# A change to a kernel

A Trainium2 kernel in raw Bass. Each change is traced through the code before it is run; then its result is given, and at the end why.

## The inputs

From the reference program:

~~~python
kernel_name = 'mk_metaformer_d1_conv_nchw128_r4_4e395d'
_drawn_inputs = setup_inputs
def setup_inputs(seed: int=0):
    np.random.seed(seed)
    _w = jnp.asarray
    def _rec_inputs():
        import jax
        import jax.numpy as jnp
        _gk = jax.random.key(seed)
        x = -7.109e-05 + 0.9999 * jax.random.normal(jax.random.fold_in(_gk, 1), (8, 32, 64, 64), jnp.float32)
        return x
    x = _rec_inputs()
    def _L0_conv_setup():
        import jax, jax.numpy as jnp
        import numpy as np
        HEADS = 4
        WS = 8
        EPS = 1e-06
        key = jax.random.key(seed)
        k1, k2, k3 = jax.random.split(key, 3)
        B, C, H, W = (8, 32, 64, 64)
        x = jax.random.normal(k1, (B, C, H, W), dtype=jnp.float32)
        norm_w = jnp.ones((C,), dtype=jnp.float32)
        norm_b = jnp.zeros((C,), dtype=jnp.float32)
        qkv_w = jax.random.normal(k2, (3 * C, C), dtype=jnp.float32) * C ** (-0.5)
        qkv_b = jnp.zeros((3 * C,), dtype=jnp.float32)
        proj_w = jax.random.normal(k3, (C, C), dtype=jnp.float32) * C ** (-0.5)
        proj_b = jnp.zeros((C,), dtype=jnp.float32)
        return {'x': x, 'norm_w': norm_w, 'norm_b': norm_b, 'qkv_w': qkv_w, 'qkv_b': qkv_b, 'proj_w': proj_w, 'proj_b': proj_b}
    _L0_conv_all = _L0_conv_setup()
    _L0_conv_in = {k: v for k, v in _L0_conv_all.items() if k in ('norm_w', 'norm_b', 'qkv_w', 'qkv_b', 'proj_w', 'proj_b')}
    del _L0_conv_all
    def _L0_ffn_setup():
        import jax, jax.numpy as jnp
        import numpy as np
        B, N, D, C, E, K = (8, 2048, 32, 32, 8, 2)
        key = jax.random.key(seed)
        k0, k1, k2 = jax.random.split(key, 3)
        x = jax.random.normal(k0, (B, N, D), dtype=jnp.float32)
        router_w = jax.random.normal(k1, (D, E), dtype=jnp.float32) * 0.05
        router_b = jnp.zeros((E,), dtype=jnp.float32)
        expert_w = jax.random.normal(k2, (E, D, C), dtype=jnp.float32) * (1.0 / np.sqrt(D))
        expert_b = jnp.zeros((E, C), dtype=jnp.float32)
        return {'x': x, 'router_w': router_w, 'router_b': router_b, 'expert_w': expert_w, 'expert_b': expert_b}
    _L0_ffn_all = _L0_ffn_setup()
    _L0_ffn_in = {k: v for k, v in _L0_ffn_all.items() if k in ('router_w', 'router_b', 'expert_w', 'expert_b')}
    del _L0_ffn_all
    return {'x': x, 'L0_conv_norm_w': _L0_conv_in['norm_w'], 'L0_conv_norm_b': _L0_conv_in['norm_b'], 'L0_conv_qkv_w': _L0_conv_in['qkv_w'], 'L0_conv_qkv_b': _L0_conv_in['qkv_b'], 'L0_conv_proj_w': _L0_conv_in['proj_w'], 'L0_conv_proj_b': _L0_conv_in['proj_b'], 'L0_ffn_router_w': _L0_ffn_in['router_w'], 'L0_ffn_router_b': _L0_ffn_in['router_b'], 'L0_ffn_expert_w': _L0_ffn_in['expert_w'], 'L0_ffn_expert_b': _L0_ffn_in['expert_b']}
def setup_inputs(seed=0):
    import zlib
    import numpy as np
    out = dict(_drawn_inputs(seed))
    spreads = {'L0_conv_norm_w': (1.0, 0.2),
     'L0_conv_norm_b': (0.0, 0.1),
     'L0_conv_qkv_b': (0.0, 0.1),
     'L0_conv_proj_b': (0.0, 0.1),
     'L0_ffn_router_b': (0.0, 0.1),
     'L0_ffn_expert_b': (0.0, 0.1)}
    factors = {}
    for name, (base, spread) in spreads.items():
        noise = np.random.default_rng([zlib.crc32(name.encode()), seed]).standard_normal(out[name].shape)
        drawn = base * np.exp(spread * noise) if base else spread * noise
        out[name] = jnp.asarray(drawn.astype(out[name].dtype))
    for name, factor in factors.items():
        out[name] = (out[name] * factor).astype(out[name].dtype)
    return out
~~~

## The kernel

This version passes the check below. Parts that the changes do not touch are left out, as marked.

~~~python
from contextlib import ExitStack
import concourse.bass as bass
from concourse import mybir
B, C, H, W = 8, 32, 64, 64
HEADS, WS, E = 4, 8, 8
D = C // HEADS
TOK = WS * WS
NW = W // WS
P = 128
IMG = P // C
GROUPS = B // IMG
CHUNK = WS * W
BANDS = H // WS
CHUNKS = GROUPS * BANDS
QUAD = 4
QUADS = CHUNKS // QUAD
PAIRS = IMG // 2
HALVES = HEADS // 2
SPLITS = 3
SCALE = float(D) ** -0.5
# ... lines 21 to 31 stand in the diff
ALU = mybir.AluOpType
ACT = mybir.ActivationFunctionType
AX = mybir.AxisListType
def metaformer_block(nc, io):
    x_v = io["x"].rearrange("(g b) c y x -> g (b c) (y x)", b=IMG)
    out_v = io["out"].rearrange("(g b) c (n y) x -> (b c) g n (y x)", b=IMG, y=WS)
    with ExitStack() as ctx:
        def sb(name, shape, dt=F32):
            return ctx.enter_context(nc.sbuf_tensor(name, shape, dt))
        def sem(name):
            return ctx.enter_context(nc.semaphore(name))
        stage = sb("stage", [P, CHUNKS * CHUNK])
# ... lines 44 to 56 stand in the diff
        squares = sb("squares", [P, QUAD, CHUNK])
        probs = sb("probs", [P, 4, CHUNK])
        scaled = [(shifted if k < IMG else probs)[:, k % IMG, :] for k in range(2 * IMG)]
        std = sb("std", [P, PIECE])
        rstd = sb("rstd", [P, PIECE])
        rstd_first = sb("rstd_first", [P, QUADS, PIECE])
        stats = sb("stats", [P, CHUNKS, 6])
# ... lines 64 to 70 left out
        neg_max = sb("neg_max", [P, 4, 2 * PAIRS * HEADS])
        gate_copy = [q_sb, k_sb]
        o_tok = sb("o_tok", [P, 2, 16, 32])
        o_rden = sb("o_rden", [P, 2, 32])
        o_norm = sb("o_norm", [P, 2, 8, 32])
# ... lines 76 to 82 left out
        const, at = {}, 0
        for n, dims in WEIGHTS:
            cols = dims[0] * (dims[1] if len(dims) > 1 else 1)
            const[n] = weights[:, at:at + cols]
            if len(dims) > 1:
                const[n] = const[n].rearrange("p (a n) -> p a n", a=dims[0])
            at += cols
            if n == "c_eps":
                first_cols = at
        gate_in = out_sb[:, :, :].rearrange("p u n -> p (u n)")
        gate_sel = sb("gate_sel_sb", [P, 2 * IMG * P], BF16)
        qb_scaled = sb("qb_scaled", [P, 1])
        proj_bias = sb("proj_bias", [P, 1])
# ... lines 96 to 103 stand in the diff
        fold = sb("fold", [P, P])
        last_rows = sb("last_rows", [P, 1])
        psum = ctx.enter_context(nc.psum_tensor("psum", [P, 8, 512], F32))
        bank = [psum[:, i, :] for i in range(8)]
        SHARED, OUT_BANK, TURN_BANKS = 0, 1, (6, 7)
        score_banks = psum[:, 2:6, :]
        x_loaded = [sem(f"x_loaded{q}") for q in range(QUADS)]
        x_start_loaded = sem("x_start_loaded")
        first_loaded = sem("first_loaded")
        weights_loaded = sem("weights_loaded")
        gate_in_loaded = sem("gate_in_loaded")
        filled = sem("filled")
        x_win_ready = sem("x_win_ready")
# ... lines 117 to 119 left out
        ln1, ln2 = norm_sems("ln1"), norm_sems("ln2")
# ... lines 121 to 129 left out
        const_step = sem("const_step")
# ... lines 131 to 140 left out
        score_ps = sem("score_ps")
        max_done = sem("max_done")
# ... lines 143 to 147 left out
        o_recip = sem("o_recip")
        o_normed = sem("o_normed")
        o_back = sem("o_back")
        proj_ps = sem("proj_ps")
        x2_done = sem("x2_done")
        logits_ps = sem("logits_ps")
        gate_step = sem("gate_step")
# ... lines 155 to 161 stand in the diff
        pool_scaled = sem("pool_scaled")
        y_step = sem("y_step")
        summed = sem("summed")
        stored = sem("stored")
# ... lines 166 to 180 stand in the diff
                sp.dma_start(stage[:, q * QUAD * CHUNK + skip:(q + 1) * QUAD * CHUNK],
                             x_v[q // per, :, (q % per) * QUAD * CHUNK + skip:(q % per + 1) * QUAD * CHUNK]
                             ).then_inc(x_loaded[q], 16)
            def move_gates(ats):
                for j, at in enumerate(ats):
# ... lines 186 to 214 stand in the diff
            pool.sem_inc(pool_scaled, PS)
            for t in (mean_flat[:, :], ident_pad[:, :], bias_sel[:, :, :, :].rearrange("p e i c -> p (e i c)")):
                pool.memset(t, 0.0).then_inc(zeroed, 1)
            pool.memset(v_flat, 0.0).then_inc(filled, 1)
            pool.wait_ge(filled, 1)
            for b in range(2):
                pool.memset(v_cols[b * 64:b * 64 + 64, :, :, b, 1, :].rearrange("p u g d -> p (u g) d"),
                            1.0).then_inc(filled, 1)
                pool.wait_ge(filled, 2 + b)
            pool.wait_ge(x_start_loaded, 16)
            for q in range(QUADS):
                pool.wait_ge(x_loaded[q], 16)
                with pool.Fori(q * QUAD, (q + 1) * QUAD) as c:
                    pool.tensor_copy(
                        x_win[:, bass.ds(c * CHUNK, CHUNK)].rearrange("p (win y x) -> p win y x", win=NW, y=WS),
# ... lines 230 to 245 stand in the diff
                                   ALU.mult).then_inc(pool_scaled, 1)
            def store(quad, half, j):
                c = quad * (2 * QUAD) + (half * QUAD + j)
                pool.wait_ge(summed, c + (1 + SUM))
                pool.dma_start(out_v[:, bass.ds(quad, 1), half * QUAD + j, :].rearrange("p a n -> p (a n)"),
                               out_sb[:, j % 2, :]).then_inc(stored, 16)
# ... lines 252 to 263 stand in the diff
                        scale(i * 2 + u, j, 0)
                        if j >= 1:
                            store(i, u, j - 1)
                        scale(i * 2 + u, j, 1)
                        if j >= 1:
# ... lines 269 to 276 stand in the diff
            return slice(0, CHUNK) if half is None else slice(half * CHUNK // 2, (half + 1) * CHUNK // 2)
        def centre(pe, sems, quad, j, source, half=None, banks=(0, 1)):
            c = quad * QUAD + j
            if half != 1:
                pe.wait_ge(sems["squared"], c + (1 + XC - len(banks)))
            one = nc.tensor.matmul(bank[banks[j % len(banks)]][:, cols(half)], const["c_centre"][:, :], source(c, half),
                                   start=True, stop=True)
            if half != 0:
                one.then_inc(sems["centred_ps"], 1)
        def variances(pe, sems, quad, at=2, pieces=range(PIECES)):
            if pieces[0] == 0:
                pe.wait_ge(sems["std_ready"], quad + ONE)
                pe.wait_ge(sems["squared"], quad * QUAD + (QUAD + XC))
            for r in pieces:
                for j in range(QUAD):
                    last = nc.tensor.matmul(bank[at][32 * j:32 * j + 32, 0:PIECE], mean_pieces[r],
                                            squares[:, j, r * PIECE:r * PIECE + PIECE],
                                            start=(r == 0), stop=(r == PIECES - 1), skip_group_check=True)
            if pieces[-1] == PIECES - 1:
                last.then_inc(sems["var_ps"], 1)
        def spread(pe, sems, quad, js, banks, source, pieces=range(PIECES)):
            if pieces[0] == 0:
                pe.wait_ge(sems["rstd_ready"], quad + (1 + ONE))
                pe.wait_ge(sems["normed"], quad * QUAD + (js[-1] + 1 + NORMED - len(banks)))
# ... lines 301 to 307 left out
        def square(act, sems, quad, j, target, banks=(0, 1)):
            c = quad * QUAD + j
            centred = bank[banks[j % len(banks)]]
            act.wait_ge(sems["centred_ps"], c + 1)
            nc.scalar.activation(target[:, bass.ds(c * CHUNK, CHUNK)], centred[:, :], ACT.Copy)
            if j == 0:
                act.wait_ge(sems["var_ps"], quad + ONE)
            nc.scalar.activation(squares[:, j, :], centred[:, :], ACT.Square).then_inc(sems["squared"], 1)
        def deviations(act, sems, quad, eps, at=2):
            act.wait_ge(sems["var_ps"], quad + (1 + ONE))
            act.wait_ge(sems["rstd_ready"], quad + ONE)
            nc.scalar.activation(std[:, :], bank[at][:, 0:PIECE], ACT.Sqrt, bias=eps).then_inc(sems["std_ready"], 1)
        def reciprocals(dve, sems, quad):
            dve.wait_ge(sems["std_ready"], quad + (1 + ONE))
            dve.wait_ge(sems["rstd_ps"], quad * QUAD + ONE)
            nc.vector.reciprocal(rstd[:, :], std[:, :]).then_inc(sems["rstd_ready"], 1)
        def normalise(dve, sems, quad, j, target, banks):
            c = quad * QUAD + j
            at = bass.ds(c * CHUNK, CHUNK)
            dve.wait_ge(sems["rstd_ps"], c + (1 + ONE))
            nc.vector.tensor_tensor(target[:, at], target[:, at], bank[banks[j % len(banks)]][:, :],
                                    ALU.mult).then_inc(sems["normed"], 1)
# ... lines 330 to 333 left out
        def _(pe):
            for s, k in ((proj_ps, ONE), (ln1["var_ps"], ONE), (ln2["var_ps"], ONE),
                         (ln1["rstd_ps"], ONE), (ln2["rstd_ps"], ONE)):
                pe.sem_inc(s, k)
            pe.sem_inc(y_step, Y)
            pe.sem_inc(turned_ps, TURNED)
# ... lines 340 to 342 left out
            def constants(pe):
                pe.wait_ge(const_step, 2)
                for r in range(PIECES):
                    last = nc.tensor.matmul(bank[3 + r // 4][:, r % 4 * P:r % 4 * P + P],
                                            ident_pad[:, PIECES - r:PIECES - r + P], spread_one[:, :],
                                            start=True, stop=True)
                last.then_inc(spread_ps, 1)
            def fold_experts(pe):
                pe.wait_ge(const_step, 7)
                nc.tensor.matmul(bank[7][:, 2 * C:4 * C], fold[:, :], const["c_we"].rearrange("p a n -> p (a n)"),
                                 start=True, stop=False, skip_group_check=True)
                for eh in range(2):
                    nc.tensor.matmul(bank[7][:, (2 + eh) * C:(3 + eh) * C],
                                     bias_sel[:, eh, :, :].rearrange("p i c -> p (i c)"), const["c_eb"][:, 0, 0:C],
                                     start=False, stop=(eh == 1), skip_group_check=True)
            def spread_first(quad, pieces=range(PIECES)):
                spread(pe, ln1, quad, range(QUAD), LN1_BANKS, rstd_first[:, quad, :], pieces)
            for q in range(2):
# ... lines 361 to 374 stand in the diff
                for j in range(QUAD):
                    centre(pe, ln1, q, j, natural)
                    spread_first(q - 2, range(2 * j, 2 * j + 2))
                variances(pe, ln1, q)
            fold_experts(pe)
            nc.tensor.matmul(bank[7][:, 0:1], const["c_wp"][:, :], const["c_vb"][:, :],
# ... lines 381 to 390 left out
            def values(m):
                pe.wait_ge(k_done, m + 1)
                for w in range(NW):
                    for hl in range(2):
                        last = nc.tensor.matmul(bank[SHARED][64 * hl:64 * hl + 64, w * 64:w * 64 + 64],
                                                x_cur[:, w * TOK:w * TOK + TOK], const["c_wv"][:, hl, :],
                                                start=True, stop=True)
                last.then_inc(v_ps, 1)
            def scores(m, u, hf):
# ... lines 400 to 403 left out
                for pp in range(2):
                    for par in range(2):
                        win = hf * 4 + pp * 2 + par
                        for b in range(IMG):
                            rows = slice(C * b, C * b + C)
                            last = nc.tensor.matmul(score_banks[64 * par:64 * par + 64, b, pp * 256:pp * 256 + 256],
                                                    q_two[rows, u, win * TOK:win * TOK + TOK],
                                                    k_head[rows, u, :, win * TOK:win * TOK + TOK], start=True, stop=True)
                last.then_inc(score_ps, 1)
            def turn(n, v):
# ... lines 414 to 444 stand in the diff
                nc.tensor.matmul(bank[at][:, :], const["c_wp"][:, :], o_chan[:, :],
                                 start=True, stop=True).then_inc(proj_ps, 1)
            def tokens(c, half):
                at = cols(half)
                return act_all[:, bass.ds(c * CHUNK + at.start, at.stop - at.start)]
            def chunk(m, u, first=False, final=False):
                before = (m - 1, 1 - u)
                for hf in range(2):
# ... lines 453 to 465 left out
                    elif hf == 0:
                        pe.wait_ge(x2_done, CHUNKS - 2 + X2)
                        pe.wait_ge(v_done, CHUNKS * 2)
# ... lines 469 to 484 left out
                    if hf == 1 and not first:
                        if final:
                            pe.wait_ge(ln2["std_ready"], 1 + ONE)
# ... lines 488 to 514 left out
            def router(quad, half=None):
                if half != 1:
                    pe.wait_ge(ln2["normed"], quad * QUAD + (QUAD + NORMED))
                    pe.wait_ge(ln2["std_ready"], quad + (1 + ONE))
# ... lines 519 to 521 left out
                    one = nc.tensor.matmul(bank[2][32 * j:32 * j + 32, at], const["c_router"][:, 0, 0:C],
                                           t_norm[:, start + at.start:start + at.stop], start=True, stop=True)
                if half != 0:
                    one.then_inc(logits_ps, 1)
# ... lines 526 to 539 left out
            def experts(quad, j, eh):
# ... lines 541 to 544 left out
                for b in range(IMG):
                    last = nc.tensor.matmul(bank[6 + j % 2][32 * b:32 * b + 32, :], experts_sb[:, eh, :],
                                            scaled[eh * IMG + b], start=(eh == 0), stop=(eh == 1),
                                            skip_group_check=True)
                last.then_inc(y_step, 1)
            def next_norm(quad, at):
                if at < 2 * QUAD:
                    centre(pe, ln2, quad, at // 2, tokens, half=at % 2)
                if at in (8, 9):
                    if at == 8:
                        pe.wait_ge(gate_step, (quad - 1) * GATE_OPS + (1 + ONE))
# ... lines 556 to 576 left out
            pe.wait_ge(x2_done, CHUNKS - 1 + X2)
            for j in range(QUAD):
                centre(pe, ln2, 1, j, tokens)
            pe.wait_ge(gate_step, 1 + ONE)
# ... lines 581 to 584 left out
            pe.wait_ge(x2_done, CHUNKS + X2)
            for q in range(QUADS - 2):
                mixture(q, norm_next=True)
            mixture(QUADS - 2, enter=True)
            mixture(QUADS - 1)
        @block.scalar
        def _(act):
            for sems in (ln1, ln2):
# ... lines 593 to 598 stand in the diff
            act.wait_ge(first_loaded, 16)
            nc.scalar.activation(std[:, 0:3], const["c_eps"][:, :], ACT.Sqrt)
            def first_norm(quad):
                for j in range(QUAD):
                    square(act, ln1, quad, j, act_all)
                deviations(act, ln1, quad, const["c_eps"][:, 0:1])
# ... lines 605 to 620 left out
            def copy_keys(m):
                act.wait_ge(k_ps, m + 1)
                act.wait_ge(k_masks, m)
                nc.scalar.activation(k_sb[:, :], bank[0][:, :], ACT.Identity,
                                     bias=const["c_kb"][:, 0:1]).then_inc(k_done, 1)
            def mask_keys(m, u, h):
                if h == 0:
                    act.wait_ge(k_done, m + 1)
                one = nc.scalar.activation(k_head[:, u, h, :], k_sb[:, :], ACT.Copy,
                                           scale=const["c_masks"][:, IMG + h:IMG + h + 1])
                if h == HEADS - 1:
                    one.then_inc(k_masks, 1)
# ... lines 633 to 638 left out
            def exps(n, w):
                act.wait_ge(turned_ps, n * NW + (w + 1 + TURNED))
                nc.scalar.activation(probs[:, w % 4, :], bank[TURN_BANKS[w % 2]][:, :], ACT.Exp).then_inc(exp_done, 1)
            def chunk(m, u, first=False, final=False):
                for hf in range(2):
# ... lines 644 to 660 left out
                    if hf == 0:
                        if final:
                            square(act, ln2, 0, 1, t_norm, banks=(SHARED,))
                        else:
                            copy_keys(m + 1)
# ... lines 666 to 678 stand in the diff
            act.wait_ge(x_win_ready, CHUNKS)
            copy_queries(0, 0)
            copy_keys(0)
            for h in range(HEADS):
                mask_keys(0, 0, h)
            act.wait_ge(filled, 3)
# ... lines 685 to 697 left out
            def gate_exps(quad):
                act.wait_ge(gate_step, quad * GATE_OPS + (10 + ONE))
                nc.scalar.activation(small[:, 5, :], small[:, 4, :], ACT.Exp).then_inc(gate_exp, 1)
            def gate_logits(quad):
                act.wait_ge(logits_ps, quad + 1)
                nc.scalar.activation(logit, bank[2][:, :], ACT.Identity, bias=const["c_rb"][:, 0:1]
                                     ).then_inc(gate_step, 1)
            def gate_copies(quad, step, first=False):
                act.wait_ge(gate_step, quad * GATE_OPS + (step + ONE))
# ... lines 707 to 713 left out
                one.then_inc(gate_step, 1)
            def copy_gates(quad, j, i):
                c = quad * QUAD + j
# ... lines 717 to 728 stand in the diff
                        if norm_next and (j, i) == (1, 0):
                            deviations(act, ln2, quad + 2, const["c_eps"][:, 1:2])
                        if gate_next and (j, i) == (1, 0):
# ... lines 732 to 734 left out
                                gate_copies(quad + 1, step)
            gate_logits(0)
            layer_norm(1)
# ... lines 738 to 744 stand in the diff
        @block.vector
        def _(dve):
            for s, k in ((ln1["normed"], NORMED), (ln2["normed"], NORMED), (x2_done, X2),
                         (scaled_done, SC), (summed, SUM), (gate_step, ONE),
                         (ln1["rstd_ready"], ONE), (ln2["rstd_ready"], ONE)):
                dve.sem_inc(s, k)
            def statistics(c):
                dve.wait_ge(ln1["normed"], c + (1 + NORMED))
                nc.vector.bn_stats(stats[:, bass.ds(c, 1), :].rearrange("p a s -> p (a s)"),
                                   act_all[:, bass.ds(c * CHUNK, CHUNK)]).then_inc(stats_done, 1)
# ... lines 755 to 758 left out
            def instance_affine(g):
# ... lines 760 to 762 left out
                nc.vector.tensor_scalar(inst[:, 2, g:g + 1], inst[:, 1, g:g + 1], const["c_nw"][:, 0:1], None,
                                        ALU.mult).then_inc(inst_step, 1)
                dve.wait_ge(inst_step, g * 4 + 3)
                nc.vector.tensor_tensor(inst[:, 3, g:g + 1], moments[:, g, 0:1], inst[:, 2, g:g + 1],
                                        ALU.mult).then_inc(inst_step, 1)
# ... lines 768 to 770 left out
                nc.vector.tensor_scalar(inst_t[:, at], inst[:, 3, g:g + 1].to_broadcast([P, BANDS]),
                                        -1.0, const["c_nb"][:, 0:1], ALU.mult, ALU.add).then_inc(affine_ready, 1)
            def first_norm(quad):
                for j in range(QUAD):
                    normalise(dve, ln1, quad, j, act_all, LN1_BANKS)
            def reciprocals_first(quad):
                dve.wait_ge(ln1["std_ready"], quad + (1 + ONE))
                nc.vector.reciprocal(rstd_first[:, bass.ds(quad, 1), :].rearrange("p a n -> p (a n)"), std[:, :]
                                     ).then_inc(ln1["rstd_ready"], 1)
            def constants():
                dve.wait_ge(zeroed, 3)
                dve.wait_ge(first_loaded, 16)
                nc.vector.tensor_copy(mean_flat[:, :].rearrange("p (r q) -> p r q", r=PIECES)[:, :, 0:C:PIECES],
                                      const["c_mean"][:, 0:C:PIECES].unsqueeze(1).to_broadcast([P, PIECES, IMG])
                                      ).then_inc(mean_ready, 1)
                nc.vector.tensor_reduce(spread_one[:, :], const["c_spread"].rearrange("p j n -> p n j"),
                                        AX.X, ALU.add).then_inc(const_step, 1)
                dve.wait_ge(weights_loaded, 16)
                nc.vector.tensor_copy(ident_pad[:, PIECES:PIECES + P], const["c_ident"][:, :]).then_inc(const_step, 1)
                nc.vector.tensor_copy(bias_sel[:, :, :, C - 1],
                                      const["c_ident"][:, 0:E].rearrange("p (e i) -> p e i", e=2)).then_inc(const_step, 1)
                nc.vector.tensor_tensor(block_ones[:, :], const["c_ident"][:, :], const["c_centre"][:, :],
                                        ALU.subtract).then_inc(const_step, 1)
                nc.vector.tensor_reduce(last_rows[:, :], const["c_ident"][:, C - 1:P:C], AX.X, ALU.add
                                        ).then_inc(const_step, 1)
                dve.wait_ge(const_step, 5)
                nc.vector.tensor_scalar(last_rows[:, :], last_rows[:, :], -float(C), None, ALU.mult
                                        ).then_inc(const_step, 1)
                dve.wait_ge(const_step, 6)
                nc.vector.scalar_tensor_tensor(out=fold[:, :], in0=block_ones[:, :], scalar=last_rows[:, 0:1],
                                               in1=const["c_ident"][:, :], op0=ALU.mult, op1=ALU.add
                                               ).then_inc(const_step, 1)
                dve.wait_ge(spread_ps, 1)
                nc.vector.tensor_copy(spread_pieces[:, :, :].rearrange("p (a r) n -> p a (r n)", a=2),
                                      psum[:, 3:5, :]).then_inc(spread_ready, 1)
# ... lines 806 to 812 left out
            dve.wait_ge(weights_loaded, 16)
# ... lines 814 to 820 left out
            for j in range(QUAD):
                normalise(dve, ln1, QUADS - 1, j, act_all, LN1_BANKS)
                if j >= 1:
                    statistics((QUADS - 1) * QUAD + j - 1)
            dve.wait_ge(bias_ps, 1)
            nc.vector.tensor_tensor(proj_bias[:, :], bank[7][:, 0:1], const["c_pb"][:, :],
                                    ALU.add).then_inc(biases_ready, 1)
            nc.vector.tensor_copy(experts_sb[:, :, :].rearrange("p a n -> p (a n)"), bank[7][:, 2 * C:4 * C]
                                  ).then_inc(experts_ready, 1)
            statistics(CHUNKS - 1)
# ... lines 831 to 845 stand in the diff
                t = o_tok[:, hf, :, :]
                nc.vector.transpose(t.rearrange("p g c -> p (g c)"), bank[OUT_BANK][:, :]).then_inc(o_turned, 1)
# ... lines 848 to 861 stand in the diff
                nc.vector.transpose(o_chan[:, hf * 256:hf * 256 + 256],
                                    o_norm[:, hf, :, :].rearrange("p g c -> p (g c)")).then_inc(o_back, 1)
            def residual(n, bank_at=0):
                dve.wait_ge(proj_ps, n + 1 + ONE)
                at = bass.ds(n * CHUNK, CHUNK)
                nc.vector.scalar_tensor_tensor(out=act_all[:, at], in0=bank[bank_at][:, :], scalar=proj_bias[:, 0:1],
                                               in1=x_win[:, at], op0=ALU.add, op1=ALU.add).then_inc(x2_done, 1)
# ... lines 869 to 883 stand in the diff
                    reciprocals(dve, ln2, 0)
            chunk(0, first=True)
            with dve.Fori(0, CHUNKS // 2 - 1) as i:
                chunk(i * 2 + 1)
                chunk(i * 2 + 2)
            chunk(CHUNKS - 1, final=True)
# ... lines 890 to 895 stand in the diff
            def g(t):
                return t.rearrange("p (g e) -> p g e", e=E)
            v = nc.vector
            rank8 = const["c_rank"][:, :].unsqueeze(1).to_broadcast([P, CHUNK // E, E])
            best, second, best_rank, second_rank, gap, e_gap, total, p_best, p_second = range(9)
            def gates(quad, n):
                dve.wait_ge(gate_step, quad * GATE_OPS + (n + ONE))
# ... lines 903 to 949 left out
            def combine(quad, j):
                c = quad * QUAD + j
                dve.wait_ge(y_step, c * 2 + (2 + Y))
                dve.wait_ge(out_free, c + 1)
                nc.vector.tensor_tensor(
                    out_sb[:, j % 2, :].rearrange("p (y win x) -> p win y x", win=NW, y=WS),
                    bank[6 + j % 2][:, :].rearrange("p (win y x) -> p win y x", win=NW, y=WS),
                    act_all[:, bass.ds(c * CHUNK, CHUNK)].rearrange("p (win y x) -> p win y x", win=NW, y=WS),
                    ALU.add).then_inc(summed, 1)
            def mixture(quad, gate_next=False, norm_next=False):
# ... lines 960 to 968 stand in the diff
                            dve.wait_ge(y_step, c * 2 + (k // IMG + 1))
                        if k % IMG != 0:
                            dve.wait_ge(gate_ps, c * 8 + (k + 1))
                            nc.vector.tensor_tensor(scaled[k], x_rep[:, j // 2, k % IMG, j % 2, :],
                                                    gate_bank(k, not norm_next), ALU.mult).then_inc(scaled_done, 1)
# ... lines 974 to 995 left out
def _layout(i):
# ... lines 997 to 1031 left out
    c = {
# ... lines 1033 to 1035 left out
        "c_eps": np.tile(np.array([EPS_CONV, EPS_FFN, EPS_INST], f), (P, 1)),
# ... lines 1037 to 1042 left out
        "c_router": router.reshape(P, QUAD, P), "c_rb": np.tile(w["ffn_router_b"], P // E).reshape(P, 1),
        "c_rank": np.tile(np.arange(E, 0, -1, dtype=f), (P, 1)),
# ... lines 1045 to 1062 left out
~~~

## The check

Each version is built for the chip and then run in the instruction-level simulator with its race detector on. The run must end, and the outputs must be finite and agree with the reference within bounds. A version can fail by a data race, a semaphore race, a deadlock, NaN or inf, wrong values, a read of memory that it has not written, or a refusal by the build. The simulator fills memory that was never written with NaN and refuses most reads of bytes that still belong to an earlier tile.

## Change 1, to the kernel above

~~~diff
--- before.py
+++ after.py
@@ -21,11 +21,10 @@
 EPS_CONV, EPS_FFN, EPS_INST = 1e-6, 1e-5, 1e-6
 PIECES = 8
 PIECE = CHUNK // PIECES
-WEIGHTS = (("c_centre", (P,)), ("c_mean", (C,)), ("c_spread", (QUAD, P)), ("c_eps", (3,)),
+WEIGHTS = (("c_centre", (P,)), ("c_mean", (C,)), ("c_eps", (3,)), ("c_ident", (P,)), ("c_spread", (QUAD, P)),
            ("c_wq", (P,)), ("c_wk", (P,)), ("c_wv", (2, IMG * C // 2)), ("c_qb", (1,)), ("c_kb", (1,)), ("c_vb", (1,)),
            ("c_wp", (P,)), ("c_pb", (1,)), ("c_nw", (1,)), ("c_nb", (1,)), ("c_masks", (IMG + HEADS,)),
-           ("c_ident", (P,)), ("c_router", (QUAD, P)), ("c_rb", (1,)), ("c_rank", (E,)),
-           ("c_we", (2, C)), ("c_eb", (QUAD, P)))
+           ("c_router", (QUAD, P)), ("c_rb", (1,)), ("c_rank", (E,)), ("c_we", (2, C)), ("c_eb", (QUAD, P)))
 FAR = -3.0e38
 F32 = mybir.dt.float32
 BF16 = mybir.dt.bfloat16
@@ -44,13 +43,13 @@
         x_win = sb("x_win", [P, CHUNKS * CHUNK])
         act_all = sb("act_all", [P, CHUNKS * CHUNK])
         half = 2 * IMG * CHUNK
-        q_two = sb("q_two", [P, 2, CHUNK])
+        q_two = stage[:, 0:2 * CHUNK].rearrange("p (u n) -> p u n", u=2)
         k_head = stage[:, half:2 * half].rearrange("p (u h n) -> p u h n", u=2, h=HEADS)
         x_rep = stage[:, :].rearrange("p (v b j n) -> p v b j n", v=2, b=IMG, j=2)
         t_norm = x_win
         window_work = sb("window_work", [P, 4 * CHUNK])
         shifted = window_work[:, :].rearrange("p (s n) -> p s n", s=4)
-        shifted_unit = window_work[:, :].rearrange("p (u s g k) -> p u (s g) k", u=2, s=2, k=TOK)
+        shifted_unit = window_work[:, :].rearrange("p (u b h k) -> p u b h k", u=2, b=IMG, k=TOK)
         out_sb = sb("out_sb", [P, 2, CHUNK])
         v_cols = sb("v_cols", [P, 2, NW * IMG * HALVES, 2, 2, D])
         v_flat = v_cols[:].rearrange("p u g b n d -> p (u g b n d)")
@@ -96,8 +95,9 @@
         experts_sb = sb("experts_sb", [P, 2, C])
         mean_flat = sb("mean_flat", [P, PIECES * (C + 1)])
         mean_pieces = [mean_flat[:, r * C:r * C + C] for r in range(PIECES)]
-        ident_pad = sb("ident_pad", [P, PIECES + P])
-        spread_one = sb("spread_one", [P, P])
+        ident_pad = sb("ident_pad", [P, PIECES + P], BF16)
+        spread_one = sb("spread_one", [P, P], BF16)
+        ones = sb("ones", [IMG, CHUNK])
         spread_pieces = sb("spread_pieces", [P, PIECES, P])
         bias_sel = sb("bias_sel", [P, 2, IMG, C])
         block_ones = sb("block_ones", [P, P])
@@ -155,7 +155,8 @@
         gate_exp = sem("gate_exp")
         gates_in = [sem(f"gates_in{j}") for j in range(QUAD)]
         x_rep_in = [sem(f"x_rep_in{u}") for u in range(2)]
-        x_rep_pool = sem("x_rep_pool")
+        x_rep_act = [sem(f"x_rep_act{u}") for u in range(2)]
+        last_set = sem("last_set")
         gate_ps = sem("gate_ps")
         scaled_done = sem("scaled_done")
         gate_copied = sem("gate_copied")
@@ -166,15 +167,14 @@
         out_free = sem("out_free")
         XC, NORMED, X2, TURNED, EXP, SC, Y, PS, SUM, OUT, ONE = 2, 4, 3, 2, 2, 2, 2, 2, 2, 2, 1
         GATE_OPS = 25
-        POOL_IMAGES = 1
-        REPEATS = (IMG * IMG * 16, (IMG - POOL_IMAGES) * IMG * 16)
+        REPEATS, ACT_REPEATS = IMG * IMG * 16, IMG // 2 * IMG * 16
         DVE_UNITS = 2 * IMG - 2
         ACT_STEPS = (0, 21, 23)
         block = ctx.enter_context(nc.Block())
         @block.sync
         def _(sp):
             per = BANDS // QUAD
-            start = 2 * CHUNK
+            start = CHUNK
             sp.dma_start(stage[:, 0:start], x_v[0, :, 0:start]).then_inc(x_start_loaded, 16)
             for q in range(QUADS):
                 skip = start if q == 0 else 0
@@ -186,29 +186,40 @@
                     for s in range(SPLITS):
                         sp.dma_start(gate_rows[32 * s:32 * s + 32, bass.ds(at, CHUNK)],
                                      gate_parts[32 * j:32 * j + 32, s, :]).then_inc(gates_in[j], 16)
-            def repeat_tokens(at, pair):
-                for b in range(IMG if pair == 0 else IMG - POOL_IMAGES):
+            def repeat_tokens(at, pair, images=range(IMG // 2)):
+                for b in images:
                     for e in range(IMG):
-                        sp.dma_start(x_rep[32 * e:32 * e + 31, pair, b, :, :].rearrange("p j n -> p (j n)"),
-                                     t_norm[32 * b:32 * b + 31, bass.ds(at, 2 * CHUNK)]).then_inc(x_rep_in[pair], 16)
+                        sp.dma_start(x_rep[32 * e:32 * e + 32, pair, b, :, :].rearrange("p j n -> p (j n)"),
+                                     t_norm[32 * b:32 * b + 32, bass.ds(at, 2 * CHUNK)]).then_inc(x_rep_in[pair], 16)
+            def last_channels(quad):
+                sp.wait_ge(logits_ps, quad + 1)
+                at = quad * (QUAD * CHUNK)
+                sp.dma_start(t_norm[C - 1:P:C, bass.ds(at, QUAD * CHUNK)].rearrange("p (j n) -> p j n", j=QUAD),
+                             ones[:, :].unsqueeze(1).to_broadcast([IMG, QUAD, CHUNK])).then_inc(last_set, 16)
             first = [j * CHUNK for j in range(QUAD)]
-            sp.wait_ge(ln2["normed"], QUAD + NORMED)
             sp.wait_ge(filled, 5)
-            repeat_tokens(first[0], 0)
-            sp.wait_ge(filled, 6)
-            repeat_tokens(first[2], 1)
+            last_channels(0)
+            sp.wait_ge(last_set, 16)
+            repeat_tokens(first[0], 0, range(IMG))
+            repeat_tokens(first[2], 1, range(IMG))
+            last_channels(1)
             sp.wait_ge(gate_step, GATE_OPS + ONE)
             move_gates(first)
-            with sp.Fori(0, QUADS - 1) as q:
+            def quad_ahead(q, after=True):
                 used0, used1 = sp.snap(q * (2 * QUAD) + (4 + Y)), sp.snap(q * (2 * QUAD) + (8 + Y))
                 split = sp.snap(q * GATE_OPS + (2 * GATE_OPS + ONE))
                 ats = [sp.snap(q * (QUAD * CHUNK) + (QUAD + j) * CHUNK) for j in range(QUAD)]
                 sp.wait_ge(y_step, used0)
+                sp.wait_ge(last_set, sp.snap(q * 16 + 32))
                 repeat_tokens(ats[0], 0)
                 sp.wait_ge(gate_step, split)
                 move_gates(ats)
                 sp.wait_ge(y_step, used1)
                 repeat_tokens(ats[2], 1)
+                if after:
+                    last_channels(q + 2)
+            for q in range(QUADS - 1):
+                quad_ahead(q, after=(q + 2 < QUADS))
         @block.gpsimd
         def _(pool):
             pool.sem_inc(out_free, OUT)
@@ -230,16 +241,24 @@
                         stage[:, bass.ds(c * CHUNK, CHUNK)].rearrange("p (y win x) -> p win y x", win=NW, y=WS),
                     ).then_inc(x_win_ready, 1)
             pool.memset(gate_rows[:, :], 0.0).then_inc(filled, 1)
-            pool.wait_ge(x_win_ready, CHUNKS)
-            pool.wait_ge(ln1["centred_ps"], CHUNKS)
-            pool.memset(stage[:, 0:half], 1.0).then_inc(filled, 1)
-            pool.wait_ge(score_ps, 2 * CHUNKS)
-            pool.memset(stage[:, half:2 * half], 1.0).then_inc(filled, 1)
-            pool.wait_ge(filled, 6)
+            pool.memset(ones[:, :], 1.0).then_inc(filled, 1)
+            def divide(n, hf):
+                pool.wait_ge(o_recip, n * 2 + (hf + 1))
+                t = o_tok[:, hf, :, :]
+                for p in range(PAIRS):
+                    last = pool.tensor_tensor(
+                        o_norm[:, hf, :, p * 16:p * 16 + 16].rearrange("p g (b d) -> p g b d", b=2),
+                        t[:, p * 8:p * 8 + 8, :].rearrange("p g (b n d) -> p g b n d", b=2, n=2)[:, :, :, 0, :],
+                        o_rden[:, hf, p * 16:p * 16 + 16].rearrange("p (g b) -> p g b", b=2).unsqueeze(3)
+                        .to_broadcast([P, 8, 2, D]), ALU.mult)
+                last.then_inc(o_normed, 1)
+            with pool.Fori(0, CHUNKS) as n:
+                for hf in range(2):
+                    divide(n, hf)
             def scale(quad, j, i):
                 c = quad * QUAD + j
                 if j % 2 == 0 and i == 0:
-                    pool.wait_ge(x_rep_in[j // 2], quad * REPEATS[j // 2] + REPEATS[j // 2])
+                    pool.wait_ge(x_rep_in[j // 2], quad * (REPEATS - ACT_REPEATS) + REPEATS)
                 pool.wait_ge(gate_copied, c * 2 + (i + 1))
                 pool.wait_ge(y_step, c * 2 + (i + 1))
                 pool.tensor_tensor(scaled[i * IMG], x_rep[:, j // 2, 0, j % 2, :], gate_copy[i][:, :],
@@ -252,12 +271,6 @@
             def left(quad, half, j):
                 pool.wait_ge(stored, quad * (2 * QUAD * 16) + (half * QUAD + j + 1) * 16)
                 pool.sem_inc(out_free, 1)
-            def repeat_tokens(quad, b):
-                at = (quad * QUAD + 2) * CHUNK
-                pool.wait_ge(y_step, quad * (2 * QUAD) + Y)
-                for e in range(IMG):
-                    pool.dma_start(x_rep[32 * e:32 * e + 31, 1, b, :, :].rearrange("p j n -> p (j n)"),
-                                   t_norm[32 * b:32 * b + 31, bass.ds(at, 2 * CHUNK)]).then_inc(x_rep_pool, 16)
             with pool.Fori(0, QUADS // 2) as i:
                 for u in range(2):
                     for j in range(QUAD):
@@ -269,8 +282,6 @@
                             left(i, u, j - 1)
                         if j == 0 and u == 1:
                             left(i, 0, QUAD - 1)
-                        if j < POOL_IMAGES:
-                            repeat_tokens(i * 2 + u, IMG - 1 - j)
                     store(i, u, QUAD - 1)
                 left(i, 1, QUAD - 1)
         def cols(half):
@@ -361,14 +372,13 @@
                 for j in range(QUAD):
                     if q == 0 and j == 0:
                         pe.wait_ge(x_start_loaded, 16)
-                    if j == (2 if q == 0 else 0):
+                    if j == (1 if q == 0 else 0):
                         pe.wait_ge(x_loaded[q], 16)
                     centre(pe, ln1, q, j, natural)
                 if q == 0:
+                    constants(pe)
                     pe.wait_ge(mean_ready, 1)
                 variances(pe, ln1, q)
-                if q == 0:
-                    constants(pe)
             pe.wait_ge(spread_ready, 1)
             for q in range(2, QUADS):
                 pe.wait_ge(x_loaded[q], 16)
@@ -414,31 +424,28 @@
                 if v % 2 == 0:
                     pe.wait_ge(shifted_done, n * 4 + (v // 2 + 1))
                 pe.wait_ge(exp_done, n * NW + (v + 1))
-                unit, pp = v // 2, v % 2
-                for half_b in range(2):
-                    for hh in range(HALVES):
-                        k = half_b * HALVES + hh
-                        at = pp * 256 + hh * P
-                        last = nc.tensor.transpose(bank[TURN_BANKS[v % 2]][:, k * P:k * P + P],
-                                                   shifted[:, unit % 2 * 2 + half_b, at:at + P], const["c_ident"][:, :])
+                unit, hh = v // 2, v % 2
+                for b in range(IMG):
+                    heads = shifted_unit[:, unit % 2, b, HALVES * hh:HALVES * hh + HALVES, :]
+                    last = nc.tensor.transpose(bank[TURN_BANKS[v % 2]][:, b * P:b * P + P],
+                                               heads.rearrange("p h k -> p (h k)"), const["c_ident"][:, :])
                 last.then_inc(turned_ps, 1)
             def weigh(n, u, v):
-                hf, ip, pp = v // 4, v // 2 % 2, v % 2
+                hf, pp, hh = v // 4, v // 2 % 2, v % 2
                 if v == 0:
                     pe.wait_ge(v_done, n * 2 + 2)
                 if v % 4 == 0:
                     pe.wait_ge(o_turned, n * 2 + hf)
                 pe.wait_ge(exp_done, n * NW + (v + 1 + EXP))
                 for par in range(2):
-                    for hh in range(HALVES):
-                        for half_b in range(2):
-                            b, win = ip * 2 + half_b, hf * 4 + pp * 2 + par
-                            at, k = hh * 256 + (win % 4) * TOK, half_b * HALVES + hh
-                            last = nc.tensor.matmul(
-                                bank[OUT_BANK][C * b:C * b + C, at:at + TOK],
-                                v_cols[:, u, (win * IMG + b) * HALVES + hh, :, :, :].rearrange("p b n d -> p (b n d)"),
-                                probs[:, v % 4, k * P + par * TOK:k * P + par * TOK + TOK],
-                                start=True, stop=True)
+                    win = pp * 2 + par
+                    at = hh * 256 + win * TOK
+                    for b in range(IMG):
+                        group = ((hf * 4 + win) * IMG + b) * HALVES + hh
+                        last = nc.tensor.matmul(bank[OUT_BANK][C * b:C * b + C, at:at + TOK],
+                                                v_cols[:, u, group, :, :, :].rearrange("p b n d -> p (b n d)"),
+                                                probs[:, v % 4, b * P + par * TOK:b * P + par * TOK + TOK],
+                                                start=True, stop=True)
                 last.then_inc(pv_ps, 1)
             def project(n, at=SHARED):
                 pe.wait_ge(o_back, n * 2 + 2)
@@ -593,6 +600,8 @@
                 act.sem_inc(sems["squared"], XC)
                 act.sem_inc(sems["std_ready"], ONE)
             act.sem_inc(exp_done, EXP)
+            for u in range(2):
+                act.sem_inc(x_rep_act[u], ONE)
             act.dma_start(weights[:, 0:first_cols], io["weights"][:, 0:first_cols]).then_inc(first_loaded, 16)
             act.dma_start(weights[:, first_cols:], io["weights"][:, first_cols:]).then_inc(weights_loaded, 16)
             act.dma_start(gate_in, io["gate_sel"]).then_inc(gate_in_loaded, 16)
@@ -666,13 +675,16 @@
                     exps(m, 4 * hf)
                     if hf == 0 and final:
                         square(act, ln2, 0, 2, t_norm, banks=(SHARED,))
+                    elif hf == 0:
+                        mask_keys(m + 1, 1 - u, 0)
                     elif not final:
-                        mask_keys(m + 1, 1 - u, 2 * hf)
+                        mask_keys(m + 1, 1 - u, 3)
                     exps(m, 4 * hf + 1)
                     if hf == 0 and final:
                         square(act, ln2, 0, 3, t_norm, banks=(SHARED,))
-                    elif not final:
-                        mask_keys(m + 1, 1 - u, 2 * hf + 1)
+                    elif hf == 0:
+                        mask_keys(m + 1, 1 - u, 1)
+                        mask_keys(m + 1, 1 - u, 2)
             instance_deviation(0)
             act.wait_ge(affine_ready, 1)
             current(0)
@@ -717,12 +729,23 @@
                 act.wait_ge(gate_ps, c * 8 + (i * IMG + 1))
                 act.wait_ge(pool_scaled, c * 2 + (i + 1))
                 nc.scalar.activation(gate_copy[i][:, :], bank[4][:, :], ACT.Copy).then_inc(gate_copied, 1)
+            def repeat_tokens(quad, pair, b):
+                act.wait_ge(y_step, (quad - 1) * 2 * QUAD + (4 * pair + 4 + Y))
+                act.wait_ge(last_set, quad * 16 + 16)
+                at = (quad * QUAD + 2 * pair) * CHUNK
+                for e in range(IMG):
+                    act.dma_start(x_rep[32 * e:32 * e + 32, pair, b, :, :].rearrange("p j n -> p (j n)"),
+                                  t_norm[32 * b:32 * b + 32, at:at + 2 * CHUNK]).then_inc(x_rep_act[pair], 16)
             def mixture(quad, gate_next=False, norm_next=False):
                 if gate_next:
                     gate_logits(quad + 1)
                 for j in range(QUAD):
                     for i in range(2):
                         copy_gates(quad, j, i)
+                        if j == 0 and quad > 0:
+                            repeat_tokens(quad, 1, 2 + i)
+                        if j == 2 and quad + 1 < QUADS:
+                            repeat_tokens(quad + 1, 0, 2 + i)
                         if norm_next and j == 0:
                             square(act, ln2, quad + 2, 2 * i, t_norm)
                             square(act, ln2, quad + 2, 2 * i + 1, t_norm)
@@ -738,7 +761,7 @@
             gate_exps(0)
             for step in (21, 23):
                 gate_copies(0, step, first=True)
-            with act.Fori(0, QUADS - 2) as q:
+            for q in range(QUADS - 2):
                 mixture(q, gate_next=True, norm_next=True)
             mixture(QUADS - 2, gate_next=True)
             mixture(QUADS - 1)
@@ -831,15 +854,16 @@
             instance_moments(1)
             dve.wait_ge(gate_in_loaded, 16)
             nc.vector.tensor_copy(gate_sel[:, :], gate_in)
-            def shift(m, hf, ip):
-                unit = hf * 2 + ip
+            def shift(m, hf, pp):
+                unit = hf * 2 + pp
                 dve.wait_ge(score_ps, m * 2 + (hf + 1))
-                t = score_banks[:, 2 * ip:2 * ip + 2, :].rearrange("p b (g k) -> p (b g) k", k=TOK)
-                nc.vector.tensor_reduce(neg_max[:, unit, :], t, AX.X, ALU.max, negate=True).then_inc(max_done, 1)
+                t = score_banks[:, :, pp * 256:pp * 256 + 256].rearrange("p b (h k) -> p b h k", k=TOK)
+                m_t = neg_max[:, unit, :].rearrange("p (b h) -> p b h", h=HEADS)
+                nc.vector.tensor_reduce(m_t, t, AX.X, ALU.max, negate=True).then_inc(max_done, 1)
                 dve.wait_ge(max_done, m * 4 + (unit + 1))
                 dve.wait_ge(turned_ps, m * NW + (2 * unit - 2 + TURNED))
-                nc.vector.tensor_tensor(shifted_unit[:, unit % 2, :, :], t,
-                                        neg_max[:, unit, :].unsqueeze(2).to_broadcast([P, 2 * PAIRS * HEADS, TOK]),
+                nc.vector.tensor_tensor(shifted_unit[:, unit % 2, :, :, :], t,
+                                        m_t.unsqueeze(3).to_broadcast([P, IMG, HEADS, TOK]),
                                         ALU.add).then_inc(shifted_done, 1)
             def divide(n, hf):
                 dve.wait_ge(pv_ps, n * NW + (4 * hf + 4))
@@ -848,14 +872,6 @@
                 dve.wait_ge(o_turned, n * 2 + (hf + 1))
                 nc.vector.reciprocal(o_rden[:, hf, :], t.rearrange("p g (b n d) -> p (g b) n d", b=2, n=2)[:, :, 1, 0]
                                      ).then_inc(o_recip, 1)
-                dve.wait_ge(o_recip, n * 2 + (hf + 1))
-                for p in range(PAIRS):
-                    last = nc.vector.tensor_tensor(
-                        o_norm[:, hf, :, p * 16:p * 16 + 16].rearrange("p g (b d) -> p g b d", b=2),
-                        t[:, p * 8:p * 8 + 8, :].rearrange("p g (b n d) -> p g b n d", b=2, n=2)[:, :, :, 0, :],
-                        o_rden[:, hf, p * 16:p * 16 + 16].rearrange("p (g b) -> p g b", b=2).unsqueeze(3)
-                        .to_broadcast([P, 8, 2, D]), ALU.mult)
-                last.then_inc(o_normed, 1)
             def turn_back(n, hf):
                 dve.wait_ge(o_normed, n * 2 + (hf + 1))
                 dve.wait_ge(proj_ps, n + ONE)
@@ -869,15 +885,15 @@
             def chunk(m, first=False, final=False):
                 for hf in range(2):
                     shift(m, hf, 0)
+                    if not first:
+                        turn_back(m - 1, hf)
                     shift(m, hf, 1)
                     if hf == 0 and first:
                         instance_affine(1)
                     if hf == 0 and not first:
                         divide(m - 1, 1)
-                        turn_back(m - 1, 1)
                     if hf == 1:
                         divide(m, 0)
-                        turn_back(m, 0)
                     if hf == 1 and not first:
                         residual(m - 1)
                 if final:
@@ -890,6 +906,7 @@
             for j in range(QUAD):
                 normalise(dve, ln2, 0, j, t_norm, LN2_FIRST)
             divide(CHUNKS - 1, 1)
+            turn_back(CHUNKS - 1, 0)
             turn_back(CHUNKS - 1, 1)
             def wide(k):
                 return small[:, k, :].unsqueeze(2).to_broadcast([P, CHUNK // E, E])
@@ -960,9 +977,8 @@
                 for j in range(QUAD):
                     c = quad * QUAD + j
                     if j % 2 == 0:
-                        dve.wait_ge(x_rep_in[j // 2], quad * REPEATS[j // 2] + REPEATS[j // 2])
-                    if j == 2:
-                        dve.wait_ge(x_rep_pool, quad * (POOL_IMAGES * IMG * 16) + POOL_IMAGES * IMG * 16)
+                        dve.wait_ge(x_rep_in[j // 2], quad * (REPEATS - ACT_REPEATS) + REPEATS)
+                        dve.wait_ge(x_rep_act[j // 2], quad * ACT_REPEATS + ONE)
                     for k in range(2 * IMG):
                         n = j * 2 * IMG + k
                         if k % IMG == 1:
~~~

### Trace

1. Hunks in diff order.
 - `WEIGHTS`: `c_spread` moves behind `c_eps` and `c_ident`; `c_ident` moves forward.
 - `q_two` becomes `stage[:, 0:1024]`; `shifted_unit` is laid out as (u, b, h, k).
 - `ident_pad` and `spread_one` become BF16; `ones` [4, 512] is new.
 - Semaphores `x_rep_act[0..1]` and `last_set` are new; `x_rep_pool` goes. REPEATS = 256, ACT_REPEATS = 128.
 - SP: the first load is one chunk; 32-row copies, `last_channels`, and an unrolled `quad_ahead`.
 - Pool: the two stage memsets and the pool DMAs go; `ones` memset and `divide` arrive.
 - PE: `x_loaded[0]` wait at j = 1, `constants` before `variances(0)`, new `turn` and `weigh` indices.
 - ACT: increments of `x_rep_act`, mask order, `repeat_tokens`, unrolled mixtures.
 - DVE: `shift` per window pair, `turn_back` moved, two new waits in `mixture`.

2. Weights. `first_cols` is taken at `if n == "c_eps"`. Before, the columns up to there were c_centre 128, c_mean 32, c_spread 512 and c_eps 3, so 675. After, they are 128 + 32 + 3 = 163. `c_ident` takes 163:291 and `c_spread` 291:803. The DMA counted by `first_loaded` therefore carries only 0:163, and `c_spread` arrives with `weights[:, first_cols:]`, counted by `weights_loaded`.

3. Who reads `c_spread`? DVE `constants()` is printed whole and unchanged: `wait_ge(zeroed, 3)`, `wait_ge(first_loaded, 16)`, a copy from `c_mean`, then `tensor_reduce(spread_one[:, :], const["c_spread"]...)`, and only then `wait_ge(weights_loaded, 16)`. The function has no wait on the second DMA before that read. `zeroed` is counted by Pool memsets and says nothing about the load. Could `first_loaded` imply the second DMA? No: it is issued later, on another semaphore, and the Trainium skill's DMA page says only the full count means that a DMA's data landed.

4. Could the call site close it? A `dve.wait_ge(weights_loaded, 16)` stands after lines 806 to 812, and the call itself is not printed. `variances(pe, ln1, 0)` waits `mean_ready`, which only `constants()` raises, so the call has to come before any `normalise` of ln1. The internal wait on `weights_loaded` would be redundant if the call stood behind the outer one. The internal order, wait after reduce, fits a call made when only the first part has landed. The read at columns 291:803 then has no order against the DMA write.

5. Dtypes. `spread_one` is now the BF16 output of an add reduction over four elements, with no wrapper around the printed line. Would a builder check on low-precision accumulation refuse it? Such a check exists among those named, but its exact rule, and any enclosing permission in omitted lines, is not shown. This remains a second risk. The matmul itself has both operands in BF16 and an fp32 PSUM output, which is consistent.

6. `q_two` in stage. ACT waits `x_win_ready` at CHUNKS before its first `copy_queries`, so Pool has read all of stage. PE's ln1 centre matmuls precede its query matmul, and matmuls complete in program order. The copies of tokens over 0:4096 come after `last_channels(0)`, which waits `logits_ps` 1. That router needs ln2 `normed` of quad 0, issued by DVE after the final chunk's shifts. The old reads are finished.

7. Channel 31. The removed memsets supplied ones in row 31 of each group. Now `t_norm[C - 1:P:C]` is set to 1 after the router has read the quad, and all 32 rows are copied. `filled` runs 1, 2, 3, 4 (gate_rows), 5 (ones), and SP waits 5. `last_set`: 16 is awaited before the second DMA, 32 before the third, 48 before the fourth. One is in flight at a time, so ACT's `quad * 16 + 16` cannot be met by mixed increments.

8. Token copies. `x_rep_in` is 256 for quad 0 and 128 more each quad, matching `quad * 128 + 256`. `x_rep_act` starts at 1 and gains 2 * 4 * 16 = 128 per quad: waits 1, 129, 257, 385. ACT at quad 0, j = 2 waits `y_step` 6 = 2 + 4, so chunks 0 and 1 are consumed. At quad 3, j = 0 it waits 26 = 2 + 24. Pool reads only image 0, which SP brings. Does `last_channels(1)` before `move_gates(first)` form a cycle? It needs router(1); where PE issues that is left out.

9. Attention indices. Scores put par in the rows, b in the bank, and pp * 256 + head * 64 in the columns. `shift` takes that pp for all b and h. The transpose of 2 heads gives rows (head, key) and columns (par, query) at b * 128. `weigh` takes b * 128 + par * 64 with group ((hf * 4 + win) * 4 + b) * 2 + hh and writes hh * 256 + win * 64. This is the old placement. `turned_ps` for unit n still covers both transposes of unit n - 2.

10. `divide` on Pool touches SBUF only. For chunk m, DVE runs `turn_back(m-1, 0)`, `divide(m-1, 1)`, `turn_back(m-1, 1)`, `divide(m, 0)`. Each rewrite of `o_tok[hf]` follows the `o_normed` wait of its last use, and each Pool write of `o_norm[hf]` waits an `o_recip` raised after the preceding `turn_back`. The last chunk turns back both halves. The place of `project` in PE's chunk is left out.

11. Masks 0, 1, 2 run in half 0 and 3 in half 1, so all four are covered. SP's `snap` of plain integers has no shown rule. PE's `constants` before the `mean_ready` wait needs `const_step` 2, from DVE work that does not wait on `variances`.

12. Weighing: the unordered read of `c_spread` against the second weight DMA stands at the start of the kernel and is met first when it runs. The BF16 reduction might stop the build earlier, but that rests on an unseen rule. Since the conflict is a DVE read against a DMA write with no semaphore between, the race detector is expected to report it.

Verdict before the run: it fails with a data race (chance of passing: 9 in 100).

### Result

The version was refused by the build.

~~~text
ValueError: Not accumulating in float32! This might be a precision bug. Fix or silence `with nc.allow_low_precision(reason=...):`
  line 1076, in kernel: metaformer_block(nc, io)
  line 768, in metaformer_block: @block.vector
  line 829, in _: constants()
  line 809, in constants: nc.vector.tensor_reduce(spread_one[:, :], const["c_spread"].rearrange("p j n -> p n j"),
~~~

## Trying a fix

Step 5 raised this: the refused call at line 809, in `constants`, is the add reduction into `spread_one`, made BF16 by the change. An fp32 `fold` sum, rounded by a copy, keeps BF16 operands; step 3's early `c_spread` read needs `weights_loaded` first.

~~~diff
--- before.py
+++ after.py
@@ -807,7 +807,9 @@
                                       const["c_mean"][:, 0:C:PIECES].unsqueeze(1).to_broadcast([P, PIECES, IMG])
                                       ).then_inc(mean_ready, 1)
-                nc.vector.tensor_reduce(spread_one[:, :], const["c_spread"].rearrange("p j n -> p n j"),
-                                        AX.X, ALU.add).then_inc(const_step, 1)
                 dve.wait_ge(weights_loaded, 16)
+                nc.vector.tensor_reduce(fold[:, :], const["c_spread"].rearrange("p j n -> p n j"),
+                                        AX.X, ALU.add).then_inc(mean_ready, 1)
+                dve.wait_ge(mean_ready, 2)
+                nc.vector.tensor_copy(spread_one[:, :], fold[:, :]).then_inc(const_step, 1)
                 nc.vector.tensor_copy(ident_pad[:, PIECES:PIECES + P], const["c_ident"][:, :]).then_inc(const_step, 1)
                 nc.vector.tensor_copy(bias_sel[:, :, :, C - 1],
~~~

The sum is fp32, `c_spread` has landed, and `mean_ready` 2 orders the copy. The copy keeps `const_step` at its old count, and `fold` is rewritten only after the wait for 6. PE waits `const_step` 2 before `mean_ready` 1, so the extra increment is harmless. Rounding is harmless if `c_spread` holds selector values, which is likely. The larger risks are the left-out places of `router` and `project`, and `snap` of integers. Chance of passing: 66 in 100.

The patched version passed the check.

The run confirms that the build accepts the fp32 sum followed by a copy, and that values and order pass the check; the patched version was not run on a chip. The patch cures the refused reduction and keeps both BF16 operands, at the price of one more copy and one more wait. That `c_spread` holds selector values is a guess at left-out lines. The moved `weights_loaded` wait was not tested alone. Declaring `spread_one` in F32 again would also make the sum float32, but it gives up part of the change, leaves the BF16 `ident_pad` as the other operand of the matmul, and was not tried.

## Why change 1 failed

The deciding rule comes from the builder: it refuses an add reduction that does not accumulate in float32, as this one with its BF16 output, unless the code grants a permission for it. `c_spread` is `(QUAD, P)`, so each output here is a sum over four entries. Before the change, the same instruction was protected by the tile's default `dt=F32`, and the earlier `first_cols` put `c_spread` in the first load.

On a chip. The build refuses this version, so no program exists and nothing reaches a chip.

The trace in hindsight. Step 12 went wrong by ranking. It put the unordered read first "when it runs", yet a refusal by the build comes before any run.

Step 5 had pointed to the right line and the right kind of check, then left it as "a second risk" because "its exact rule" and "any enclosing permission in omitted lines" were not shown. The printed code points the other way. `constants()` is shown with its reduction and no wrapper, its output was F32 until this diff, so no permission was needed, and the diff adds none. Step 5 also says that such a check exists "among those named", which the printed text does not support: the section on the check names the build's part only as "a refusal by the build".

The finding of steps 2 and 3 holds as a reading of the code, and the message places the call that step 4 inferred: line 829 follows the body of `constants()` directly, ahead of the outer wait on `weights_loaded`. No run showed the race, since the failing version was never built. The patched version cannot have it, because its wait on `weights_loaded` stands before the reduction.

To carry over. When a diff turns a tile to a narrower dtype such as BF16, look at every instruction that writes it, changed or not, and check whether one is an add reduction without a permission. A refusal by the build comes before any fault that only a run can show.
